# Sharing the start-up one-hot construction between VectorE and ScalarE, with the ScalarE start-up sequence rearranged

A Trainium2 kernel in raw Bass, reviewed for correctness before it was run.

## The reference

~~~python
import numpy as np
import jax
import jax.numpy as jnp
def _softmax(x, axis=-1):
    return jax.nn.softmax(x, axis=axis)
def _gelu(x):
    return jax.nn.gelu(x, approximate=True)
def _silu(x):
    return jax.nn.silu(x)
def _sigmoid(x):
    return jax.nn.sigmoid(x)
def _layernorm(x, axis=-1, eps=1e-05):
    m = jnp.mean(x, axis=axis, keepdims=True)
    v = jnp.var(x, axis=axis, keepdims=True)
    return (x - m) / jnp.sqrt(v + eps)
def _scatter_add(tgt, idx, src, axis=0):
    return tgt.at[idx].add(src)
def _segment_sum(src, seg, n):
    return jax.ops.segment_sum(src, seg, n)
kernel_name = 'mk_dlrm_tower_d1_rec_r8_55f27a'
def setup_inputs(seed: int=0):
    np.random.seed(seed)
    _w = jnp.asarray
    def _rec_inputs():
        import jax
        import jax.numpy as jnp
        _tk = jax.random.key(seed)
        ids = jnp.stack([jax.random.randint(jax.random.fold_in(_tk, 200 + f), (2048,), 0, v, jnp.int32) for f, v in enumerate([1000, 1000, 12500, 1000, 1250, 125000, 1250, 12500, 1000, 1250, 12500, 1000, 12500, 1000, 1250, 1000, 1250, 12500, 1000, 12500, 1000, 1250, 12500, 1250, 1000, 1000])], axis=1)
        tbl_0 = 0.05 * jax.random.normal(jax.random.fold_in(_tk, 500 + 0), (1000, 128), jnp.float32)
        tbl_1 = 0.05 * jax.random.normal(jax.random.fold_in(_tk, 500 + 1), (1000, 128), jnp.float32)
        tbl_2 = 0.05 * jax.random.normal(jax.random.fold_in(_tk, 500 + 2), (12500, 128), jnp.float32)
        tbl_3 = 0.05 * jax.random.normal(jax.random.fold_in(_tk, 500 + 3), (1000, 128), jnp.float32)
        tbl_4 = 0.05 * jax.random.normal(jax.random.fold_in(_tk, 500 + 4), (1250, 128), jnp.float32)
        tbl_5 = 0.05 * jax.random.normal(jax.random.fold_in(_tk, 500 + 5), (125000, 128), jnp.float32)
        tbl_6 = 0.05 * jax.random.normal(jax.random.fold_in(_tk, 500 + 6), (1250, 128), jnp.float32)
        tbl_7 = 0.05 * jax.random.normal(jax.random.fold_in(_tk, 500 + 7), (12500, 128), jnp.float32)
        tbl_8 = 0.05 * jax.random.normal(jax.random.fold_in(_tk, 500 + 8), (1000, 128), jnp.float32)
        tbl_9 = 0.05 * jax.random.normal(jax.random.fold_in(_tk, 500 + 9), (1250, 128), jnp.float32)
        tbl_10 = 0.05 * jax.random.normal(jax.random.fold_in(_tk, 500 + 10), (12500, 128), jnp.float32)
        tbl_11 = 0.05 * jax.random.normal(jax.random.fold_in(_tk, 500 + 11), (1000, 128), jnp.float32)
        tbl_12 = 0.05 * jax.random.normal(jax.random.fold_in(_tk, 500 + 12), (12500, 128), jnp.float32)
        tbl_13 = 0.05 * jax.random.normal(jax.random.fold_in(_tk, 500 + 13), (1000, 128), jnp.float32)
        tbl_14 = 0.05 * jax.random.normal(jax.random.fold_in(_tk, 500 + 14), (1250, 128), jnp.float32)
        tbl_15 = 0.05 * jax.random.normal(jax.random.fold_in(_tk, 500 + 15), (1000, 128), jnp.float32)
        tbl_16 = 0.05 * jax.random.normal(jax.random.fold_in(_tk, 500 + 16), (1250, 128), jnp.float32)
        tbl_17 = 0.05 * jax.random.normal(jax.random.fold_in(_tk, 500 + 17), (12500, 128), jnp.float32)
        tbl_18 = 0.05 * jax.random.normal(jax.random.fold_in(_tk, 500 + 18), (1000, 128), jnp.float32)
        tbl_19 = 0.05 * jax.random.normal(jax.random.fold_in(_tk, 500 + 19), (12500, 128), jnp.float32)
        tbl_20 = 0.05 * jax.random.normal(jax.random.fold_in(_tk, 500 + 20), (1000, 128), jnp.float32)
        tbl_21 = 0.05 * jax.random.normal(jax.random.fold_in(_tk, 500 + 21), (1250, 128), jnp.float32)
        tbl_22 = 0.05 * jax.random.normal(jax.random.fold_in(_tk, 500 + 22), (12500, 128), jnp.float32)
        tbl_23 = 0.05 * jax.random.normal(jax.random.fold_in(_tk, 500 + 23), (1250, 128), jnp.float32)
        tbl_24 = 0.05 * jax.random.normal(jax.random.fold_in(_tk, 500 + 24), (1000, 128), jnp.float32)
        tbl_25 = 0.05 * jax.random.normal(jax.random.fold_in(_tk, 500 + 25), (1000, 128), jnp.float32)
        _rk = jax.random.fold_in(_tk, 7)
        r_dense_proj = -0.000520686 + 1.00062 * jax.random.normal(jax.random.fold_in(_rk, 101), (2048, 128), jnp.float32)
        W_top1 = 0.0405887 * jax.random.normal(jax.random.fold_in(_tk, 801), (607, 512), jnp.float32)
        W_top2 = 0.0441942 * jax.random.normal(jax.random.fold_in(_tk, 802), (512, 256), jnp.float32)
        W_top3 = 0.0625 * jax.random.normal(jax.random.fold_in(_tk, 803), (256, 1), jnp.float32)
        b_top1 = jnp.zeros((512,), jnp.float32)
        b_top2 = jnp.zeros((256,), jnp.float32)
        return (r_dense_proj, ids, tbl_0, tbl_1, tbl_2, tbl_3, tbl_4, tbl_5, tbl_6, tbl_7, tbl_8, tbl_9, tbl_10, tbl_11, tbl_12, tbl_13, tbl_14, tbl_15, tbl_16, tbl_17, tbl_18, tbl_19, tbl_20, tbl_21, tbl_22, tbl_23, tbl_24, tbl_25, W_top1, b_top1, W_top2, b_top2, W_top3)
    r_dense_proj, ids, tbl_0, tbl_1, tbl_2, tbl_3, tbl_4, tbl_5, tbl_6, tbl_7, tbl_8, tbl_9, tbl_10, tbl_11, tbl_12, tbl_13, tbl_14, tbl_15, tbl_16, tbl_17, tbl_18, tbl_19, tbl_20, tbl_21, tbl_22, tbl_23, tbl_24, tbl_25, W_top1, b_top1, W_top2, b_top2, W_top3 = _rec_inputs()
    def _L0_rec_setup():
        import jax, jax.numpy as jnp
        import numpy as np
        key = jax.random.key(seed)
        k1, k2 = jax.random.split(key)
        B, N_SPARSE, D = (2048, 26, 128)
        dense_proj = jax.random.normal(k1, (B, D), dtype=jnp.float32)
        sparse_embs = jax.random.normal(k2, (B, N_SPARSE, D), dtype=jnp.float32)
        return {'dense_proj': dense_proj, 'sparse_embs': sparse_embs}
    _L0_rec_all = _L0_rec_setup()
    _L0_rec_in = {k: v for k, v in _L0_rec_all.items() if k in ()}
    del _L0_rec_all
    return {'r_dense_proj': r_dense_proj, 'ids': ids, 'tbl_0': tbl_0, 'tbl_1': tbl_1, 'tbl_2': tbl_2, 'tbl_3': tbl_3, 'tbl_4': tbl_4, 'tbl_5': tbl_5, 'tbl_6': tbl_6, 'tbl_7': tbl_7, 'tbl_8': tbl_8, 'tbl_9': tbl_9, 'tbl_10': tbl_10, 'tbl_11': tbl_11, 'tbl_12': tbl_12, 'tbl_13': tbl_13, 'tbl_14': tbl_14, 'tbl_15': tbl_15, 'tbl_16': tbl_16, 'tbl_17': tbl_17, 'tbl_18': tbl_18, 'tbl_19': tbl_19, 'tbl_20': tbl_20, 'tbl_21': tbl_21, 'tbl_22': tbl_22, 'tbl_23': tbl_23, 'tbl_24': tbl_24, 'tbl_25': tbl_25, 'W_top1': W_top1, 'b_top1': b_top1, 'W_top2': W_top2, 'b_top2': b_top2, 'W_top3': W_top3}
def reference(r_dense_proj, ids, tbl_0, tbl_1, tbl_2, tbl_3, tbl_4, tbl_5, tbl_6, tbl_7, tbl_8, tbl_9, tbl_10, tbl_11, tbl_12, tbl_13, tbl_14, tbl_15, tbl_16, tbl_17, tbl_18, tbl_19, tbl_20, tbl_21, tbl_22, tbl_23, tbl_24, tbl_25, W_top1, b_top1, W_top2, b_top2, W_top3):
    import jax
    import jax.numpy as jnp
    def _L0_rec_ref(dense_proj, sparse_embs):
        import jax, jax.numpy as jnp
        import numpy as np
        all_vecs = jnp.concatenate([dense_proj[:, None, :], sparse_embs], axis=1)
        n = all_vecs.shape[1]
        interactions = jnp.einsum('bnd,bmd->bnm', all_vecs, all_vecs)
        rows, cols = np.triu_indices(n, k=1)
        interact_flat = interactions[:, rows, cols]
        return jnp.concatenate([dense_proj, interact_flat], axis=1)
    e = jnp.stack([tbl_0[ids[:, 0]], tbl_1[ids[:, 1]], tbl_2[ids[:, 2]], tbl_3[ids[:, 3]], tbl_4[ids[:, 4]], tbl_5[ids[:, 5]], tbl_6[ids[:, 6]], tbl_7[ids[:, 7]], tbl_8[ids[:, 8]], tbl_9[ids[:, 9]], tbl_10[ids[:, 10]], tbl_11[ids[:, 11]], tbl_12[ids[:, 12]], tbl_13[ids[:, 13]], tbl_14[ids[:, 14]], tbl_15[ids[:, 15]], tbl_16[ids[:, 16]], tbl_17[ids[:, 17]], tbl_18[ids[:, 18]], tbl_19[ids[:, 19]], tbl_20[ids[:, 20]], tbl_21[ids[:, 21]], tbl_22[ids[:, 22]], tbl_23[ids[:, 23]], tbl_24[ids[:, 24]], tbl_25[ids[:, 25]]], axis=1)
    z = _L0_rec_ref(r_dense_proj, e)
    z = z.reshape(z.shape[0], -1)
    h = jnp.concatenate([z, r_dense_proj], axis=1)
    h = jnp.maximum(h @ W_top1 + b_top1, 0.0)
    h = jnp.maximum(h @ W_top2 + b_top2, 0.0)
    y = h @ W_top3
    return y
_drawn_inputs = setup_inputs
def setup_inputs(seed=0):
    import zlib
    import numpy as np
    out = dict(_drawn_inputs(seed))
    spreads = {'b_top1': (0.0, 0.1), 'b_top2': (0.0, 0.1)}
    factors = {}
    for name, (base, spread) in spreads.items():
        noise = np.random.default_rng([zlib.crc32(name.encode()), seed]).standard_normal(out[name].shape)
        drawn = base * np.exp(spread * noise) if base else spread * noise
        out[name] = jnp.asarray(drawn.astype(out[name].dtype))
    for name, factor in factors.items():
        out[name] = (out[name] * factor).astype(out[name].dtype)
    return out
~~~

## The kernel before

This version passed the check below.

~~~python
from contextlib import ExitStack
import numpy as np
import concourse.bass as bass
from concourse import mybir
F32 = mybir.dt.float32
F32R = mybir.dt.float32r
I32 = mybir.dt.int32
ACT = mybir.ActivationFunctionType
ALU = mybir.AluOpType
P = 128
D = 128
TABLES = 26
VECS = TABLES + 1
LOOKUPS = 10
LOOK_ROWS = 1000
LOOK_K = 125
LOOK_CH = LOOK_ROWS // LOOK_K
UNIT_CH = LOOK_CH // 2
LOAD_K = LOOK_K // 16 * 16
RAWS = 4
SLOTS = 5
TURN_UNIT = SLOTS - 1
GATHERS = TABLES - LOOKUPS
ROWS = GATHERS
ROW = 28
HALF = ROW // 2
FOLD = HALF - 1
QUAD = 32
Y_PARTS = P // QUAD
PAIRS = VECS * (VECS - 1) // 2
CHUNKS = 3
CHUNK = PAIRS // CHUNKS
GROUP = 4
GROUPS = GATHERS // GROUP
HALF_GATHERS = GATHERS // 2
HALF_GROUPS = HALF_GATHERS // GROUP
DUOS = LOOKUPS // 2
DUO_BANK = (2, 0, 1, 0, 1)
DUO_BACK = (5, 3, 3, 2, 2)
EARLY = 4
PARTS = 4
GRAM_PARTS = tuple(QUAD * n // PARTS for n in range(PARTS + 1))
H1, H2 = 512, 256
def pair_rows(fields):
    vector = [0] + [1 + f for f in fields]
    rows = []
    for i in range(FOLD):
        for p in range(VECS):
            a, b = (p, i + HALF) if p < i + HALF else (i, p - FOLD)
            a, b = sorted((vector[a], vector[b]))
            rows.append(a * VECS - a * (a + 1) // 2 + b - a - 1)
    return np.array(rows)
def build(nc, dense_rows, ids, look_ids, tables, look_tables, w1_dense, w1_pairs, b1, w2, b2, w3,
          fold_mask, identity, row_numbers, out):
    batch = dense_rows.shape[1]
    tiles = batch // P
    pairs = tiles // 2
    assert tiles % 2 == 0 and pairs >= 3 and len(tables) == GATHERS and GROUPS == 4
    PAIR = 2 * P
    with ExitStack() as ctx:
        def sb(name, shape, dt=F32):
            return ctx.enter_context(nc.sbuf_tensor(name, shape, dt))
        def psum(name, shape):
            return ctx.enter_context(nc.psum_tensor(name, shape, F32))
        def sem(name):
            return ctx.enter_context(nc.semaphore(name))
        ids_sb = sb("ids_sb", [P, tiles, GATHERS], I32)
        vecs = [sb(f"vecs{j}", [P, ROWS, D]) for j in range(2)]
        vecs_both = sb("vecs_T", [D, 2, P, ROW])
        vecs_T = [vecs_both[:, j, :, :] for j in range(2)]
        raw = [sb(f"raw{k}", [P, LOOK_CH * D]) for k in range(RAWS)]
        look_hi = sb("look_hi", [LOOK_K, LOOKUPS, LOOK_CH, D], F32R)
        look_lo = sb("look_lo", [LOOK_K, LOOKUPS, LOOK_CH, D], F32R)
        assert LOOKUPS % 2 == 0 and LOOKUPS % SLOTS == 0
        STEP_IDS = LOOKUPS // 2
        step_ids = [sb(f"step_ids{a}", [P, STEP_IDS, PAIR], I32) for a in range(2)]
        onehot = sb("onehot", [LOOK_K, SLOTS, UNIT_CH, PAIR], F32R)
        looked = sb("looked", [D, LOOKUPS, PAIR])
        row_no = sb("row_no", [P, LOOK_CH])
        gram_rows = sb("gram_rows", [P, 2, FOLD, QUAD])
        pair_rows_sb = sb("pair_rows_sb", [P, PAIRS])
        block_ip = pair_rows_sb[:, :].rearrange("p (i m) -> p i m", i=FOLD)
        dense_new = sb("dense_new", [D, PAIR])
        dense_T = sb("dense_T", [D, PAIR])
        pairs_T = sb("pairs_T", [P, CHUNKS, PAIR])
        h1_T = raw[3][:, 0:H1 // P * PAIR].rearrange("p (c b) -> p c b", c=H1 // P)
        h2_T = raw[0][:, 0:H2 // P * PAIR].rearrange("p (c b) -> p c b", c=H2 // P)
        y_rows = raw[1][:, 0:PAIR // Y_PARTS]
        w1_sb = sb("w1_sb", [P, 1 + CHUNKS, H1])
        w2_sb = sb("w2_sb", [P, H1 // P, H2])
        b2_sb = sb("b2_sb", [P, H2 // P])
        w3_sb = sb("w3_sb", [P, H2 // P, QUAD])
        ident = sb("ident", [P, P])
        mask = sb("mask", [P, FOLD, FOLD], I32)
        look_odd = psum("look_odd", [D, 512])
        vec_act = [psum(f"vec_act{j}", [P, GROUP, P]) for j in range(2)]
        gram = psum("gram", [P, QUAD, QUAD])
        small = psum("small", [P, 512])
        hid1 = psum("hid1", [P, 2, PAIR])
        look_bank = psum("look_ps", [D, 512])
        hid1_bank = hid1[:, :, :].rearrange("p o b -> p (o b)")
        look_ps = [look_bank[:, :], look_odd[:, :], hid1_bank]
        pairs_ps = small[:, 0:CHUNKS * P].rearrange("p (c b) -> p c b", c=CHUNKS)
        hid2 = hid1
        y_ps = small[:, 0:PAIR // Y_PARTS]
        pairs_end = look_bank[:, 0:CHUNKS * P].rearrange("p (c b) -> p c b", c=CHUNKS)
        gram_banks = gram[:, :, :].rearrange("p g n -> p (g n)")
        vec_banks = [bank[:, :, :].rearrange("p v b -> p (v b)") for bank in vec_act]
        hid1_end = [look_bank[:, 0:PAIR], gram_banks[:, 0:PAIR], gram_banks[:, 512:512 + PAIR], vec_banks[0][:, 0:PAIR]]
        hid2_end = [small[:, 0:PAIR], vec_banks[1][:, 0:PAIR]]
        y_ends = [hid1[:, 0, 0:PAIR // Y_PARTS], look_odd[:, 0:PAIR // Y_PARTS]]
        def raw_table(f):
            return raw[f % RAWS][0:LOOK_K, :].rearrange("p (c d) -> p c d", c=LOOK_CH)
        w1_dense_raw = raw[LOOKUPS % RAWS][:, 0:2 * H1].rearrange("p (c n) -> p c n", c=2)
        tile_ids_in, ids_in = sem("tile_ids_in"), sem("ids_in")
        dense_new_in, dense_in = sem("dense_new_in"), sem("dense_in")
        gathered = [[sem(f"gathered{j}_{h}") for h in range(2)] for j in range(2)]
        first_ids_in = sem("first_ids_in")
        step_ids_in = [sem(f"step_ids_in{a}") for a in range(2)]
        table_in = [sem(f"table_in{n}") for n in range(LOOKUPS)]
        table_high, table_split = sem("table_high"), sem("table_split")
        w1_dense_in = sem("w1_dense_in")
        onehot_made, onehot_used, looked_up = sem("onehot_made"), sem("onehot_used"), sem("looked_up")
        early_merged, late_merged = sem("early_merged"), sem("late_merged")
        fold_begun = sem("fold_begun")
        ident_in, weights_in, mask_in, row_no_in = sem("ident_in"), sem("weights_in"), sem("mask_in"), sem("row_no_in")
        dve_set, w1d_summed = sem("dve_set"), sem("w1d_summed")
        turned, copied = sem("turned"), sem("copied")
        dense_placed = sem("dense_placed")
        gram_ready, gram_turned = sem("gram_ready"), sem("gram_turned")
        half_turned, half_copied, folded = sem("half_turned"), sem("half_copied"), sem("folded")
        pairs_ready, pairs_copied = sem("pairs_ready"), sem("pairs_copied")
        h1_ready, h1_copied = sem("h1_ready"), sem("h1_copied")
        h2_ready, h2_copied = sem("h2_ready"), sem("h2_copied")
        y_ready, y_copied, y_out = sem("y_ready"), sem("y_copied"), sem("y_out")
        def at(n):
            return bass.ds(n * P, P)
        def positive(n):
            return not isinstance(n, int) or n > 0
        FIRST_TURN, SECOND_TURN = 6, 4
        def q_bank(j, q):
            return q % 2
        def units(a):
            return [(i, (a * LOOKUPS + i) // 2, (a * LOOKUPS + i) % 2) for i in range(LOOKUPS)]
        with nc.Block() as block:
            @block.sync
            def _(sp):
                def load_dense_new(pair):
                    if positive(pair):
                        sp.wait_ge(dense_placed, 2 * pair)
                    sp.dma_start(dense_new[:, :], dense_rows[:, bass.ds(pair * PAIR, PAIR)]).then_inc(dense_new_in, 16)
                def load_dense(pair):
                    if positive(pair):
                        sp.wait_ge(h1_ready, 2 * pair)
                    sp.dma_start(dense_T[:, :], dense_rows[:, bass.ds(pair * PAIR, PAIR)]).then_inc(dense_in, 16)
                def load_step(s, a, pair, tables=slice(0, STEP_IDS), loaded=None):
                    if positive(s - 1):
                        sp.wait_ge(onehot_made, LOOKUPS * (s - 1))
                    count = (tables.stop - tables.start) * PAIR
                    src = look_ids[a, bass.ds(pair * STEP_IDS * PAIR + tables.start * PAIR, count)]
                    sp.dma_start(step_ids[a][:, tables, :].rearrange("p f b -> p (f b)"),
                                 src.unsqueeze(0).broadcast_to([P, count])).then_inc(loaded or step_ids_in[a], 16)
                def load_table(f):
                    if f >= RAWS:
                        sp.wait_ge(table_split, f - RAWS + 1)
                    src = look_tables[f].rearrange("(p c) d -> p c d", c=LOOK_CH)
                    for rows in (slice(0, LOAD_K), slice(LOAD_K, LOOK_K)):
                        sp.dma_start(raw_table(f)[rows], src[rows]).then_inc(table_in[f], 16)
                def load_weight(dst, src):
                    sp.dma_start(dst, src).then_inc(weights_in, 16)
                sp.dma_start(ids_sb[:, 0, :], ids[:, 0, :]).then_inc(tile_ids_in, 16)
                sp.dma_start(row_no[:, :], row_numbers).then_inc(row_no_in, 16)
                load_step(0, 0, 0, slice(0, 1), first_ids_in)
                sp.dma_start(ids_sb[:, 1:tiles, :], ids[:, 1:tiles, :]).then_inc(ids_in, 16)
                load_table(0)
                load_step(0, 0, 0, slice(1, STEP_IDS))
                load_table(1)
                sp.dma_start(ident[:, :], identity).then_inc(ident_in, 16)
                load_dense_new(0)
                load_table(2)
                load_step(1, 1, 0)
                load_table(3)
                for f in range(4, LOOKUPS):
                    load_table(f)
                load_dense(0)
                load_step(2, 0, 1)
                sp.dma_start(mask[:, :, :].rearrange("p i q -> p (i q)"), fold_mask).then_inc(mask_in, 16)
                load_weight(b2_sb[:, :], b2)
                load_weight(w3_sb[:, :, :].rearrange("p c n -> p (c n)"), w3)
                load_weight(w1_sb[0:CHUNK, 1:3, :], w1_pairs[0:2 * CHUNK, :].rearrange("(c k) n -> k c n", k=CHUNK))
                load_weight(w1_sb[0:CHUNK, 3, :], w1_pairs[2 * CHUNK:3 * CHUNK, :])
                load_weight(w1_sb[CHUNK:CHUNK + 1, 3, :], b1)
                load_weight(w2_sb[:, :, :], w2.rearrange("(c k) n -> k c n", k=P))
                sp.wait_ge(table_split, LOOKUPS - RAWS + 1)
                sp.dma_start(w1_dense_raw, w1_dense.rearrange("(c k) n -> k c n", k=D)).then_inc(w1_dense_in, 16)
                load_step(3, 1, 1)
                load_dense_new(1)
                with sp.Fori(2, pairs) as r:
                    load_step(2 * r, 0, r)
                    load_step(2 * r + 1, 1, r)
                    load_dense(r - 1)
                    load_dense_new(r)
                load_dense(pairs - 1)
                sp.wait_ge(y_out, 16 * (pairs + 1))
            @block.gpsimd
            def _(pool):
                def gather(t):
                    j = t % 2
                    if t >= 2:
                        pool.wait_ge(turned, GROUPS * (t - 1))
                    for k in range(GATHERS):
                        nc.gpsimd.indirect_dma_start(
                            out=vecs[j][:, k, :], out_offset=None, in_=tables[k],
                            in_offset=bass.IndirectOffsetOnAxis(ap=ids_sb[:, t, k:k + 1], axis=0),
                        ).then_inc(gathered[j][k // HALF_GATHERS], 16)
                pool.wait_ge(tile_ids_in, 16)
                gather(0)
                pool.wait_ge(ids_in, 16)
                for t in range(1, tiles):
                    gather(t)
            @block.tensor
            def _(pe):
                def turn_group(t, j, q):
                    n = GROUPS * t + q
                    if positive(n - 1):
                        pe.wait_ge(copied, n - 1)
                    for v in range(GROUP):
                        last = nc.tensor.transpose(vec_act[q_bank(j, q)][:, v, :], vecs[j][:, q * GROUP + v, :],
                                                   ident[:, :])
                    last.then_inc(turned, 1)
                def rows_in(j, pair, half):
                    pe.wait_ge(gathered[j][half], 16 * HALF_GATHERS * (pair + 1))
                def turn_half(t, j, pair, half):
                    rows_in(j, pair, half)
                    for q in range(HALF_GROUPS) if half == 0 else range(HALF_GROUPS, GROUPS):
                        turn_group(t, j, q)
                def look_up(s, a, pair, i):
                    _, f, half = units(a)[i]
                    duo = f // 2
                    bank = look_ps[DUO_BANK[duo]][:, f % 2 * PAIR:(f % 2 + 1) * PAIR]
                    if isinstance(pair, int) and pair == 0 and half == 0:
                        pe.wait_ge(table_split, f + 1)
                    pe.wait_ge(onehot_made, LOOKUPS * s + i + 1)
                    if half == 0 and f % 2 == 0 and positive(DUOS * pair + duo + 1 - DUO_BACK[duo]):
                        pe.wait_ge(looked_up, DUOS * pair + duo + 1 - DUO_BACK[duo])
                    if half == 0 and f == 0 and positive(pair - 2):
                        pe.wait_ge(h2_copied, pair - 1)
                    for c in range(UNIT_CH):
                        ch = half * UNIT_CH + c
                        nc.tensor.matmul(bank, look_hi[:, f, ch, :], onehot[:, i % SLOTS, c, :],
                                         start=ch == 0, stop=False)
                        last = nc.tensor.matmul(bank, look_lo[:, f, ch, :], onehot[:, i % SLOTS, c, :],
                                                start=False, stop=ch == LOOK_CH - 1)
                    last.then_inc(onehot_used, 1)
                def pairs_out(t, j, pair, bank=pairs_ps):
                    pe.wait_ge(folded, t + 1)
                    if positive(t):
                        pe.wait_ge(pairs_copied, t)
                    if j == 0 and positive(pair - 1):
                        pe.wait_ge(y_copied, pair)
                    for c in range(CHUNKS):
                        last = nc.tensor.transpose(
                            bank[0:CHUNK, c, :],
                            pair_rows_sb[:, c * CHUNK:(c + 1) * CHUNK], ident[:, :])
                    last.then_inc(pairs_ready, 1)
                def layer1_operands(o):
                    cols = slice(o * P, (o + 1) * P)
                    operands = [(w1_sb[:, 0, cols], dense_T[:, :])]
                    for c in range(CHUNKS):
                        k = CHUNK + (c == CHUNKS - 1)
                        operands.append((w1_sb[0:k, 1 + c, cols], pairs_T[0:k, c, :]))
                    return operands
                def layer2_operand(o, c):
                    return w2_sb[:, c, o * P:(o + 1) * P], h1_T[:, c, :]
                def layer1(m, half, look=True):
                    if half == 0:
                        pe.wait_ge(pairs_copied, 2 * m + 2)
                        pe.wait_ge(dense_in, 16 * (m + 1))
                        if positive(m):
                            pe.wait_ge(h2_copied, m + 1)
                        if look:
                            pe.wait_ge(looked_up, DUOS * (m + 2) + 1)
                    if half == 1:
                        pe.wait_ge(h1_copied, 2 * m + 1)
                    for o in range(2):
                        for c, operand in enumerate(layer1_operands(2 * half + o)):
                            last = nc.tensor.matmul(hid1[:, o, :], *operand, start=c == 0, stop=c == CHUNKS)
                    last.then_inc(h1_ready, 1)
                def layer2(m, *halves):
                    for o in halves or range(H2 // P):
                        if o == 0:
                            pe.wait_ge(h1_copied, 2 * m + 2)
                        for c in range(H1 // P):
                            last = nc.tensor.matmul(hid2[:, o, :], *layer2_operand(o, c),
                                                    start=c == 0, stop=c == H1 // P - 1)
                        if o == H2 // P - 1:
                            last.then_inc(h2_ready, 1)
                def layer3_parts(bank):
                    for c in range(H2 // P):
                        for g in range(Y_PARTS):
                            last = nc.tensor.matmul(bank[g * QUAD:(g + 1) * QUAD, :], w3_sb[:, c, :],
                                                    h2_T[:, c, g * PAIR // Y_PARTS:(g + 1) * PAIR // Y_PARTS],
                                                    start=c == 0, stop=c == H2 // P - 1)
                    return last
                def layer3(m, bank=y_ps):
                    pe.wait_ge(h2_copied, m + 2)
                    if bank is y_ps:
                        pe.wait_ge(pairs_copied, 2 * m + 3)
                    layer3_parts(bank).then_inc(y_ready, 1)
                def gram_part(j, part):
                    for g in range(GRAM_PARTS[part], GRAM_PARTS[part + 1]):
                        for s in range(P // QUAD):
                            v = vecs_T[j][:, s * QUAD + g, :]
                            last = nc.tensor.matmul(
                                gram[s * QUAD:s * QUAD + VECS, g, 0:2 * FOLD], v[:, 0:VECS],
                                v.rearrange("d (h n) -> d h n", h=2)[:, :, 0:FOLD], start=True, stop=True)
                    return last
                def wait_for_vecs(t, j, pair):
                    pe.wait_ge(copied, GROUPS * (t + 1))
                    pe.wait_ge(dense_placed, t + 1)
                    if j == 0:
                        pe.wait_ge(looked_up, DUOS * (pair + 1))
                        if positive(pair):
                            pe.wait_ge(early_merged, pair)
                    elif positive(pair):
                        pe.wait_ge(late_merged, 2 * pair)
                    if positive(t):
                        pe.wait_ge(gram_turned, t)
                def gram_first(t, j, pair):
                    wait_for_vecs(t, j, pair)
                    gram_part(j, 0)
                    gram_part(j, 1)
                def gram_second(j):
                    gram_part(j, 2)
                    gram_part(j, 3).then_inc(gram_ready, 1)
                def tile(t, j, pair, first=False, mlp=True):
                    n, k, ahead = t + 1, 1 - j, pair + j
                    def unit(i):
                        look_up(t + 2, j, pair + 1, i)
                    if mlp and j == 1:
                        layer1(pair - 1, 1)
                    rows_in(k, ahead, 0)
                    unit(0)
                    turn_group(n, k, 0)
                    unit(1)
                    turn_group(n, k, 1)
                    if not first:
                        pairs_out(t - 1, j, pair)
                    unit(2)
                    unit(3)
                    unit(4)
                    if not mlp:
                        gram_first(t, j, pair)
                    if mlp and j == 1:
                        layer2(pair - 1)
                    unit(5)
                    rows_in(k, ahead, 1)
                    turn_group(n, k, 2)
                    unit(6)
                    turn_group(n, k, 3)
                    unit(7)
                    if mlp and j == 0:
                        layer1(pair - 1, 0)
                    unit(8)
                    if mlp:
                        gram_first(t, j, pair)
                        gram_second(j)
                    if mlp and j == 1:
                        layer3(pair - 1)
                    unit(9)
                    if not mlp:
                        gram_second(j)
                pe.wait_ge(dve_set, 3)
                for i in range(LOOKUPS):
                    if i == FIRST_TURN:
                        pe.wait_ge(ident_in, 16)
                        turn_half(0, 0, 0, 0)
                    look_up(0, 0, 0, i)
                for i in range(LOOKUPS):
                    if i == SECOND_TURN:
                        turn_half(0, 0, 0, 1)
                    look_up(1, 1, 0, i)
                tile(0, 0, 0, first=True, mlp=False)
                tile(1, 1, 0, mlp=False)
                pe.wait_ge(w1d_summed, 1)
                pe.wait_ge(weights_in, 6 * 16)
                with pe.Fori(1, pairs - 1) as r:
                    tile(2 * r, 0, r)
                    tile(2 * r + 1, 1, r)
                last = tiles - 1
                gram_first(last - 1, 0, pairs - 1)
                pairs_out(last - 2, 0, pairs - 1)
                layer1(pairs - 2, 0, look=False)
                gram_second(0)
                turn_half(last, 1, pairs - 1, 0)
                turn_half(last, 1, pairs - 1, 1)
                layer1(pairs - 2, 1)
                gram_first(last, 1, pairs - 1)
                pairs_out(last - 1, 1, pairs - 1, bank=pairs_end)
                layer2(pairs - 2, 0)
                gram_second(1)
                layer2(pairs - 2, 1)
                pe.wait_ge(dense_in, 16 * pairs)
                pe.wait_ge(pairs_copied, last)
                end_ops = [layer1_operands(o) for o in range(H1 // P)]
                for o in (0, 3):
                    nc.tensor.matmul(hid1_end[o], *end_ops[o][0], start=True, stop=False)
                pe.wait_ge(gram_turned, tiles)
                for o in (1, 2):
                    nc.tensor.matmul(hid1_end[o], *end_ops[o][0], start=True, stop=False)
                layer3(pairs - 2, y_ends[0])
                pairs_out(last, 1, pairs)
                pe.wait_ge(pairs_copied, tiles)
                for o in range(H1 // P):
                    for c in range(1, 1 + CHUNKS):
                        end = nc.tensor.matmul(hid1_end[o], *end_ops[o][c], start=False, stop=c == CHUNKS)
                    end.then_inc(h1_ready, 1)
                pe.wait_ge(y_copied, pairs)
                for c, o in ((0, 0), (0, 1), (1, 0), (1, 1), (2, 0), (3, 0), (2, 1), (3, 1)):
                    if o == 0:
                        pe.wait_ge(h1_copied, 2 * (pairs - 1) + c + 1)
                    end = nc.tensor.matmul(hid2_end[o], *layer2_operand(o, c), start=c == 0, stop=c == H1 // P - 1)
                    if c == H1 // P - 1:
                        end.then_inc(h2_ready, 1)
                pe.wait_ge(h2_copied, pairs + 2)
                layer3_parts(y_ends[1]).then_inc(y_ready, 1)
            def copy_group(engine_copy, bank, j, q):
                lo = 1 + q * GROUP
                return engine_copy(vecs_T[j][:, :, lo:lo + GROUP], bank[:, :, :].rearrange("d v b -> d b v"))
            @block.vector
            def _(dve):
                def turn(t):
                    dve.wait_ge(gram_ready, t + 1)
                    nc.vector.transpose(gram_rows[:, :, :, :].rearrange("p h n m -> p (h n m)"),
                                        gram[:, :, 0:2 * FOLD].rearrange("p g n -> p n g")).then_inc(gram_turned, 1)
                    dve.wait_ge(gram_turned, t + 1)
                    if positive(t):
                        dve.wait_ge(pairs_ready, t)
                    nc.vector.tensor_copy(block_ip, gram_rows[:, 1, :, 0:VECS]).then_inc(half_copied, 1)
                    dve.wait_ge(half_copied, t + 1)
                    dve.sem_inc(fold_begun, 1)
                    nc.vector.copy_predicated(block_ip[:, :, HALF:VECS], mask[:, :, :],
                                              gram_rows[:, 0, :, 1:HALF]).then_inc(folded, 1)
                def make_unit(s, a, i, f, half):
                    if positive(LOOKUPS * s + i + 1 - SLOTS):
                        dve.wait_ge(onehot_used, LOOKUPS * s + i + 1 - SLOTS)
                    for c in range(UNIT_CH):
                        ch = half * UNIT_CH + c
                        last = nc.vector.tensor_scalar(
                            onehot[:, i % SLOTS, c, :], step_ids[a][0:LOOK_K, f - a * LOOKUPS // 2, :],
                            row_no[0:LOOK_K, ch:ch + 1], None, ALU.is_equal)
                    last.then_inc(onehot_made, 1)
                def take_low(f):
                    dve.wait_ge(table_high, f + 1)
                    nc.vector.tensor_tensor(look_lo[:, f, :, :], raw_table(f), look_hi[:, f, :, :].bitcast(F32),
                                            ALU.subtract).then_inc(table_split, 1)
                def tile(t, j, pair, first=False, look=True):
                    made = units(j)
                    def unit(i):
                        if look:
                            make_unit(t + 2, j, *made[i])
                    if look:
                        dve.wait_ge(step_ids_in[j], 16 * (pair + 2))
                    for i in range(TURN_UNIT):
                        unit(i)
                    if not first:
                        turn(t - 1)
                    for i in range(TURN_UNIT, LOOKUPS):
                        unit(i)
                nc.vector.memset(gram[:, 0:16, :], 0.0).then_inc(dve_set, 1)
                nc.vector.memset(gram[:, 16:32, :], 0.0).then_inc(dve_set, 1)
                nc.vector.memset(pairs_T[96:P, CHUNKS - 1, :], 1.0).then_inc(dve_set, 1)
                dve.wait_ge(row_no_in, 16)
                dve.wait_ge(first_ids_in, 16)
                for s in range(2):
                    for i, f, half in units(s):
                        if i == 2 * (1 - s):
                            dve.wait_ge(step_ids_in[s], 16)
                        make_unit(s, s, i, f, half)
                        if half == 1:
                            take_low(f)
                tile(0, 0, 0, first=True)
                dve.wait_ge(mask_in, 16)
                tile(1, 1, 0)
                dve.wait_ge(w1_dense_in, 16)
                nc.vector.tensor_tensor(w1_sb[:, 0, :], w1_dense_raw[:, 0, :], w1_dense_raw[:, 1, :],
                                        ALU.add).then_inc(w1d_summed, 1)
                with dve.Fori(1, pairs - 1) as r:
                    tile(2 * r, 0, r)
                    tile(2 * r + 1, 1, r)
                last = tiles - 1
                turn(last - 2)
                dve.wait_ge(folded, last - 1)
                turn(last - 1)
                def turn_half(h):
                    return nc.vector.transpose(gram_rows[:, h, :, :].rearrange("p n m -> p (n m)"),
                                               gram[:, :, h * FOLD:(h + 1) * FOLD].rearrange("p g n -> p n g"))
                dve.wait_ge(gram_ready, tiles)
                dve.wait_ge(folded, last)
                turn_half(1).then_inc(half_turned, 1)
                turn_half(0).then_inc(gram_turned, 1)
                dve.wait_ge(gram_turned, tiles)
                dve.wait_ge(half_copied, tiles)
                dve.sem_inc(fold_begun, 1)
                nc.vector.copy_predicated(block_ip[:, :, HALF:VECS], mask[:, :, :],
                                          gram_rows[:, 0, :, 1:HALF]).then_inc(folded, 1)
            @block.scalar
            def _(act):
                def copy(t, j, q):
                    act.wait_ge(turned, GROUPS * t + q + 1)
                    copy_group(nc.scalar.copy, vec_act[q_bank(j, q)], j, q).then_inc(copied, 1)
                def place_dense(t, j, pair):
                    act.wait_ge(dense_new_in, 16 * (pair + 1))
                    nc.scalar.copy(vecs_T[j][:, :, 0], dense_new[:, j * P:(j + 1) * P]).then_inc(dense_placed, 1)
                def copy_pairs(t, j, bank=pairs_ps):
                    act.wait_ge(pairs_ready, t + 1)
                    nc.scalar.copy(pairs_T[0:CHUNK, :, j * P:(j + 1) * P], bank[0:CHUNK, :, :]).then_inc(pairs_copied, 1)
                def relu1(m, half):
                    act.wait_ge(h1_ready, 2 * m + half + 1)
                    nc.scalar.activation(h1_T[:, 2 * half:2 * half + 2, :], hid1[:, :, :], ACT.Relu).then_inc(h1_copied, 1)
                def relu2(m):
                    act.wait_ge(h2_ready, m + 1)
                    nc.scalar.activation(h2_T[:, 0, :], hid2[:, 0, :], ACT.Relu, bias=b2_sb[:, 0:1])
                    nc.scalar.activation(h2_T[:, 1, :], hid2[:, 1, :], ACT.Relu,
                                         bias=b2_sb[:, 1:2]).then_inc(h2_copied, 1)
                def result(m, bank=y_ps):
                    act.wait_ge(y_ready, m + 1)
                    act.wait_ge(y_out, 16 * (m + 1))
                    nc.scalar.copy(y_rows, bank).then_inc(y_copied, 1)
                    act.wait_ge(y_copied, m + 2)
                    act.dma_start(out[bass.ds(m * Y_PARTS, Y_PARTS), :], y_rows[0:P:QUAD, :]).then_inc(y_out, 16)
                def take_looked(s, a, pair, i):
                    _, f, half = units(a)[i]
                    if half == 0 or f % 2 == 0:
                        return
                    duo, lo = f // 2, f - 1
                    bank = look_ps[DUO_BANK[duo]]
                    tables = bank.rearrange("d (v j b) -> d v j b", v=2, j=2)
                    act.wait_ge(onehot_used, LOOKUPS * s + i + 1)
                    if isinstance(pair, int) and pair == 0:
                        nc.scalar.copy(vecs_both[:, :, :, 1 + ROWS + lo:1 + ROWS + f + 1].rearrange("d j b v -> d v j b"),
                                       tables).then_inc(looked_up, 1)
                    elif f < EARLY:
                        if f == 1 and positive(pair - 1):
                            act.wait_ge(early_merged, pair - 1)
                            act.wait_ge(late_merged, 2 * pair - 3)
                        nc.scalar.copy(looked[:, lo:f + 1, :].rearrange("d v b -> d (v b)"), bank).then_inc(looked_up, 1)
                    else:
                        if f == EARLY + 1 and positive(pair - 1):
                            act.wait_ge(late_merged, 2 * (pair - 1))
                        nc.scalar.copy(vecs_T[0][:, :, 1 + ROWS + lo:1 + ROWS + f + 1].rearrange("d b v -> d v b"),
                                       tables[:, :, 0, :])
                        nc.scalar.copy(looked[:, lo:f + 1, P:PAIR], tables[:, :, 1, :]).then_inc(looked_up, 1)
                def merge(j, pair, early):
                    fs = slice(0, EARLY) if early else slice(EARLY, LOOKUPS)
                    act.wait_ge(looked_up, DUOS * pair + fs.stop // 2)
                    done = early_merged if j == 0 else late_merged
                    nc.scalar.copy(vecs_T[j][:, :, 1 + ROWS + fs.start:1 + ROWS + fs.stop].rearrange("d b v -> d v b"),
                                   looked[:, fs, j * P:(j + 1) * P]).then_inc(done, 1)
                def tile(t, j, pair, first=False, mlp=True, look=True):
                    n, k = t + 1, 1 - j
                    def unit(i):
                        if look:
                            take_looked(t + 2, j, pair + 1, i)
                    if mlp and j == 1:
                        relu1(pair - 1, 1)
                    copy(n, k, 0)
                    copy(n, k, 1)
                    if not first:
                        copy_pairs(t - 1, 1 - j)
                    place_dense(n, k, pair + j)
                    if j == 0 and not first:
                        merge(1, pair, True)
                    if j == 1:
                        merge(0, pair + 1, True)
                    unit(1)
                    unit(3)
                    copy(n, k, 2)
                    unit(5)
                    copy(n, k, 3)
                    if j == 0 and not first:
                        merge(1, pair, False)
                    unit(7)
                    if mlp and j == 0:
                        relu1(pair - 1, 0)
                    if mlp and j == 1:
                        relu2(pair - 1)
                    unit(9)
                    if mlp and j == 1:
                        result(pair - 1)
                def take_high(f):
                    act.wait_ge(table_in[f], 2 * 16)
                    nc.scalar.copy(look_hi[:, f, :, :], raw_table(f)).then_inc(table_high, 1)
                act.sem_inc(y_out, 16)
                act.sem_inc(h2_copied, 1)
                act.sem_inc(y_copied, 1)
                ahead = LOOKUPS // 2
                for k in range(ahead):
                    take_high(k)
                for s in range(2):
                    for i, f, half in units(s):
                        if s == 0 and i == FIRST_TURN:
                            for q in range(HALF_GROUPS):
                                copy(0, 0, q)
                            place_dense(0, 0, 0)
                        if s == 1 and i == SECOND_TURN:
                            for q in range(HALF_GROUPS, GROUPS):
                                copy(0, 0, q)
                        take_looked(s, s, 0, i)
                        if half == 1 and f + ahead < LOOKUPS:
                            take_high(f + ahead)
                tile(0, 0, 0, first=True, mlp=False)
                act.wait_ge(dve_set, 3)
                act.wait_ge(weights_in, 6 * 16)
                tile(1, 1, 0, mlp=False)
                with act.Fori(1, pairs - 1) as r:
                    tile(2 * r, 0, r)
                    tile(2 * r + 1, 1, r)
                last = tiles - 1
                copy_pairs(last - 2, 1)
                merge(1, pairs - 1, True)
                merge(1, pairs - 1, False)
                place_dense(last, 1, pairs - 1)
                relu1(pairs - 2, 0)
                for q in range(GROUPS):
                    copy(last, 1, q)
                relu1(pairs - 2, 1)
                copy_pairs(last - 1, 0, pairs_end)
                relu2(pairs - 2)
                act.wait_ge(half_turned, 1)
                act.wait_ge(pairs_ready, last)
                nc.scalar.copy(block_ip, gram_rows[:, 1, :, 0:VECS]).then_inc(half_copied, 1)
                copy_pairs(last, 1)
                result(pairs - 2, y_ends[0])
                for o in range(H1 // P):
                    act.wait_ge(h1_ready, 2 * (pairs - 1) + o + 1)
                    nc.scalar.activation(h1_T[:, o, :], hid1_end[o], ACT.Relu).then_inc(h1_copied, 1)
                for o in range(H2 // P):
                    act.wait_ge(h2_ready, pairs - 1 + o + 1)
                    nc.scalar.activation(h2_T[:, o, :], hid2_end[o], ACT.Relu, bias=b2_sb[:, o:o + 1]).then_inc(h2_copied, 1)
                result(pairs - 1, y_ends[1])
def kernel(**inputs):
    import concourse.bacc as bacc
    from concourse.bass_utils import run_bass_kernel_spmd
    nc = bacc.Bacc("TRN2", target_bir_lowering=False, num_devices=1)
    w1 = np.asarray(inputs["W_top1"])
    dense = np.ascontiguousarray(np.asarray(inputs["r_dense_proj"]).T)
    ids = np.asarray(inputs["ids"])
    small = [f for f in range(TABLES) if inputs[f"tbl_{f}"].shape[0] == LOOK_ROWS][:LOOKUPS]
    large = [f for f in range(TABLES) if f not in small]
    arrays = {
        "dense": dense,
        "ids": np.ascontiguousarray(ids[:, large].reshape(-1, P, GATHERS).transpose(1, 0, 2)),
        "look_ids": np.ascontiguousarray(ids[:, small].T.reshape(2, LOOKUPS // 2, -1, 2 * P).transpose(0, 2, 1, 3)
                                         .reshape(2, -1)),
        "w1_dense": np.ascontiguousarray(np.concatenate([w1[0:D], w1[D + PAIRS:]], axis=0)),
        "w1_pairs": np.ascontiguousarray(w1[D:D + PAIRS][pair_rows(large + small)]),
        "b1": np.ascontiguousarray(np.asarray(inputs["b_top1"]).reshape(1, H1)),
        "w2": np.ascontiguousarray(inputs["W_top2"]),
        "b2": np.ascontiguousarray(np.asarray(inputs["b_top2"]).reshape(H2 // P, P).T),
        "w3": np.ascontiguousarray(np.pad(np.asarray(inputs["W_top3"]).reshape(H2 // P, P).T[:, :, None],
                                          ((0, 0), (0, 0), (0, QUAD - 1))).reshape(P, -1)),
        "fold_mask": np.ascontiguousarray(np.broadcast_to(
            np.triu(np.ones((FOLD, FOLD), np.int32)).reshape(1, -1), (P, FOLD * FOLD))),
        "identity": np.eye(P, dtype=np.float32),
        "row_numbers": np.arange(P * LOOK_CH, dtype=np.float32).reshape(P, LOOK_CH),
    }
    for f in range(TABLES):
        arrays[f"tbl_{f}"] = np.ascontiguousarray(inputs[f"tbl_{f}"])
    ap = {name: nc.dram_tensor(name, a.shape, mybir.dt.from_np(a.dtype), kind="ExternalInput").ap()
          for name, a in arrays.items()}
    out = nc.dram_tensor("y", (dense.shape[1] * Y_PARTS // (2 * P), 2 * P // Y_PARTS), F32, kind="ExternalOutput").ap()
    build(nc, ap["dense"], ap["ids"], ap["look_ids"], [ap[f"tbl_{f}"] for f in large],
          [ap[f"tbl_{f}"] for f in small], ap["w1_dense"], ap["w1_pairs"], ap["b1"], ap["w2"], ap["b2"],
          ap["w3"], ap["fold_mask"], ap["identity"], ap["row_numbers"], out)
    r = run_bass_kernel_spmd(nc, [arrays], core_ids=[0])
    return np.ascontiguousarray(r.results[0]["y"]).reshape(dense.shape[1], 1)
~~~

## The change

Before the first tile, VectorE builds twenty one-hot units of four chunks each, and it also splits the ten lookup tables. The change gives the last chunk of each start-up unit to ScalarE, which forms Relu(1 - |row - id|) from two activations and uses two unused rows of `looked` as scratch. The ScalarE start-up order becomes one loop over tables that interleaves these chunks with `take_high`, the first group copies and the first lookup evacuations. New semaphores `distance_made` and `last_made` order the new work for TensorE and for the id reloads.

~~~diff
--- before.py
+++ after.py
@@ -120,8 +120,9 @@
         table_in = [sem(f"table_in{n}") for n in range(LOOKUPS)]
         table_high, table_split = sem("table_high"), sem("table_split")
         w1_dense_in = sem("w1_dense_in")
         onehot_made, onehot_used, looked_up = sem("onehot_made"), sem("onehot_used"), sem("looked_up")
+        distance_made, last_made = sem("distance_made"), sem("last_made")
         early_merged, late_merged = sem("early_merged"), sem("late_merged")
         fold_begun = sem("fold_begun")
         ident_in, weights_in, mask_in, row_no_in = sem("ident_in"), sem("weights_in"), sem("mask_in"), sem("row_no_in")
         dve_set, w1d_summed = sem("dve_set"), sem("w1d_summed")
@@ -155,8 +156,10 @@
                     sp.dma_start(dense_T[:, :], dense_rows[:, bass.ds(pair * PAIR, PAIR)]).then_inc(dense_in, 16)
                 def load_step(s, a, pair, tables=slice(0, STEP_IDS), loaded=None):
                     if positive(s - 1):
                         sp.wait_ge(onehot_made, LOOKUPS * (s - 1))
+                    if isinstance(s, int) and s in (2, 3):
+                        sp.wait_ge(last_made, LOOKUPS * (s - 1))
                     count = (tables.stop - tables.start) * PAIR
                     src = look_ids[a, bass.ds(pair * STEP_IDS * PAIR + tables.start * PAIR, count)]
                     sp.dma_start(step_ids[a][:, tables, :].rearrange("p f b -> p (f b)"),
                                  src.unsqueeze(0).broadcast_to([P, count])).then_inc(loaded or step_ids_in[a], 16)
@@ -246,8 +249,10 @@
                     if half == 0 and f == 0 and positive(pair - 2):
                         pe.wait_ge(h2_copied, pair - 1)
                     for c in range(UNIT_CH):
                         ch = half * UNIT_CH + c
+                        if isinstance(pair, int) and pair == 0 and c == UNIT_CH - 1:
+                            pe.wait_ge(last_made, LOOKUPS * s + i + 1)
                         nc.tensor.matmul(bank, look_hi[:, f, ch, :], onehot[:, i % SLOTS, c, :],
                                          start=ch == 0, stop=False)
                         last = nc.tensor.matmul(bank, look_lo[:, f, ch, :], onehot[:, i % SLOTS, c, :],
                                                 start=False, stop=ch == LOOK_CH - 1)
@@ -440,12 +445,12 @@
                     dve.wait_ge(half_copied, t + 1)
                     dve.sem_inc(fold_begun, 1)
                     nc.vector.copy_predicated(block_ip[:, :, HALF:VECS], mask[:, :, :],
                                               gram_rows[:, 0, :, 1:HALF]).then_inc(folded, 1)
-                def make_unit(s, a, i, f, half):
+                def make_unit(s, a, i, f, half, chunks=UNIT_CH):
                     if positive(LOOKUPS * s + i + 1 - SLOTS):
                         dve.wait_ge(onehot_used, LOOKUPS * s + i + 1 - SLOTS)
-                    for c in range(UNIT_CH):
+                    for c in range(chunks):
                         ch = half * UNIT_CH + c
                         last = nc.vector.tensor_scalar(
                             onehot[:, i % SLOTS, c, :], step_ids[a][0:LOOK_K, f - a * LOOKUPS // 2, :],
                             row_no[0:LOOK_K, ch:ch + 1], None, ALU.is_equal)
@@ -475,9 +480,9 @@
                 for s in range(2):
                     for i, f, half in units(s):
                         if i == 2 * (1 - s):
                             dve.wait_ge(step_ids_in[s], 16)
-                        make_unit(s, s, i, f, half)
+                        make_unit(s, s, i, f, half, UNIT_CH - 1)
                         if half == 1:
                             take_low(f)
                 tile(0, 0, 0, first=True)
                 dve.wait_ge(mask_in, 16)
@@ -593,23 +598,44 @@
                     nc.scalar.copy(look_hi[:, f, :, :], raw_table(f)).then_inc(table_high, 1)
                 act.sem_inc(y_out, 16)
                 act.sem_inc(h2_copied, 1)
                 act.sem_inc(y_copied, 1)
-                ahead = LOOKUPS // 2
-                for k in range(ahead):
-                    take_high(k)
-                for s in range(2):
-                    for i, f, half in units(s):
-                        if s == 0 and i == FIRST_TURN:
-                            for q in range(HALF_GROUPS):
-                                copy(0, 0, q)
-                            place_dense(0, 0, 0)
-                        if s == 1 and i == SECOND_TURN:
-                            for q in range(HALF_GROUPS, GROUPS):
-                                copy(0, 0, q)
-                        take_looked(s, s, 0, i)
-                        if half == 1 and f + ahead < LOOKUPS:
-                            take_high(f + ahead)
+                def make_last(n):
+                    f, half = n // 2, n % 2
+                    if n == 2:
+                        act.wait_ge(step_ids_in[0], 16)
+                    if n == LOOKUPS:
+                        act.wait_ge(step_ids_in[1], 16)
+                    if n >= SLOTS:
+                        act.wait_ge(onehot_used, n + 1 - SLOTS)
+                    if n >= 2:
+                        act.wait_ge(last_made, n - 1)
+                    ch = half * UNIT_CH + UNIT_CH - 1
+                    distance = looked[0:LOOK_K, n % 2, :]
+                    nc.scalar.activation(distance, step_ids[f // STEP_IDS][0:LOOK_K, f % STEP_IDS, :], ACT.Abs,
+                                         bias=row_no[0:LOOK_K, ch:ch + 1], scale=-1.0).then_inc(distance_made, 1)
+                    act.wait_ge(distance_made, n + 1)
+                    nc.scalar.activation(onehot[:, n % SLOTS, UNIT_CH - 1, :], distance, ACT.Relu,
+                                         bias=1.0, scale=-1.0).then_inc(last_made, 1)
+                def take_first(duo):
+                    n = 4 * duo + 3
+                    take_looked(n // LOOKUPS, n // LOOKUPS, 0, n % LOOKUPS)
+                act.wait_ge(row_no_in, 16)
+                act.wait_ge(first_ids_in, 16)
+                for f in range(LOOKUPS):
+                    make_last(2 * f)
+                    make_last(2 * f + 1)
+                    take_high(f)
+                    if f == 3:
+                        for q in range(HALF_GROUPS):
+                            copy(0, 0, q)
+                        place_dense(0, 0, 0)
+                    if f == 7:
+                        for q in range(HALF_GROUPS, GROUPS):
+                            copy(0, 0, q)
+                    if f % 2 == 1 and f >= 3:
+                        take_first(f // 2 - 1)
+                take_first(DUOS - 1)
                 tile(0, 0, 0, first=True, mlp=False)
                 act.wait_ge(dve_set, 3)
                 act.wait_ge(weights_in, 6 * 16)
                 tile(1, 1, 0, mlp=False)
~~~

## The check

The check is the build for the chip, then a run in the instruction-level simulator with its race detector on. The run must end, and the outputs must be finite and agree with the reference within bounds. The ways it can end:

A. it passes
B. a data race: two accesses to the same memory (SBUF, PSUM or DRAM) that nothing orders, a PSUM bank conflict among them
C. a semaphore race: a wait that different increments can meet, or an increment or clear that is not ordered with a wait and can change what the wait sees
D. deadlock or hang: instructions wait on each other for ever, whether the build finds the cycle, the simulator stops, or the run times out
E. NaN or inf turns up in an output or on the way
F. wrong values: finite, but they differ from the reference by more than the check allows
G. a read of memory that was never written or still holds another tile's data, or an access out of bounds
H. the build refuses the kernel: no space, an operand or instruction that the hardware rules do not allow, or a check of the builder such as low-precision accumulation
I. the chip stops the program with an error

## The review, before the run

**Indices.** Unit n = 10*s + i has f = n // 2 and half = n % 2, which matches `units(a)`. `step_ids[f // STEP_IDS]` at `f % STEP_IDS` equals VectorE's `f - a * LOOKUPS // 2`. The slot `n % SLOTS` equals `i % SLOTS` because 10 is a multiple of 5. The chunk `ch = half * UNIT_CH + UNIT_CH - 1` is 3 or 7, exactly what VectorE skips with `chunks` = 3.

**onehot.** VectorE writes chunks 0–2 and ScalarE chunk 3, so the bytes are disjoint.
- TensorE waits `last_made >= LOOKUPS * s + i + 1` before its c = 3 matmuls, for integer pair 0 only. Those are the twenty split units; `tile(0…)` and `tile(1…)` call `look_up` with pair 1.
- ScalarE reuses a slot after `onehot_used >= n + 1 - SLOTS`.
- At unit 20 VectorE writes chunk 3 again. It waits `onehot_used >= 16`, so TensorE has finished unit 15 and had already waited for `last_made` 16.

**Scratch in `looked`.** Rows 0 and 1 alternate.
- Relu n waits `distance_made >= n + 1`, which covers the same-engine read after write.
- Abs n waits `last_made >= n - 1`, so Relu n-2 has finished reading.
- Pair 0 evacuations go to `vecs_both`. The first later write to these rows is `take_looked(2, 0, 1, 1)`, behind `onehot_used >= 22`. TensorE reached that only after `last_made` 20.

**step_ids.** ScalarE waits `first_ids_in` for f = 0, `step_ids_in[0]` at n = 2 and `step_ids_in[1]` at n = 10. `load_step(2…)` and `load_step(3…)` now also wait for `last_made` 10 and 20, so neither reload overtakes ScalarE's reads. No later id DMA can help meet the two 16-count waits. Loop loads need no such wait because only VectorE reads ids there.

**Deadlock, the main risk of the reorder.**
- `make_last(2f+1)` needs TensorE to finish unit 2f-4. That unit needs `table_split` f-1, hence `take_high(f-2)`, and ScalarE has already issued it.
- At f = 3 the copies wait `turned` 1 and 2, which follow units 0–5. Those units need `take_high(0..2)` and `last_made` 6, both earlier in ScalarE's order.
- `take_first` at f = 3, 5, 7, 9 takes duos 0–3, needing `onehot_used` 4, 8, 12 and 16. At f = 9, twenty last chunks and ten `take_high` are issued, so 16 is reachable.
- TensorE at unit 12 needs `looked_up` 2 (done at f = 5). At unit 16 it needs 3 (done at f = 7).
- At f = 7 the copies wait `turned` 3 and 4, after unit 13. Unit 13 needs `take_high(6)` and `last_made` 14, both done. `turn_group` there needs `copied` 1 and 2, from f = 3.
- Table loads wait `table_split` f-3. SP reaches `load_step(2…)` without needing work that waits on it.

**PSUM.** `looked_up` still counts 1–5 in duo order. Bank 0 (duos 1, 3) and bank 1 (duos 2, 4) keep their `DUO_BACK` waits. The `vec_act` banks keep theirs through `copied`.

**Numerics.** Ids and row numbers are below 1024 and exact in fp32. The distance is 0 or at least 1, so Relu gives exactly 1 or 0, and both survive float32r. The Trainium skill (ScalarE: Activation LUTs) gives scale and bias before the function, fp32 compute, and relu and abs as filler in every table set.

**Uninitialised reads.** Scratch is written on 125 partitions and read on the same 125. `row_no_in` is awaited before `row_no` is used as a bias.

**Least trusted place.** The two activations themselves: an int32 input to Abs, and the literal `bias=1.0` on a builder that had so far seen only default or tensor biases. The skill page allows immediate or per-partition biases. The float32r output already has a precedent in `take_high`, though through a copy.

Chances: A 88%, B 3%, C 1%, D 2%, E 0.5%, F 1.5%, G 0.5%, H 3%, I 0.5%.

Forecast: A.

## The result

The version passed the check. It also gave the right result on a Trainium2 chip.

## An earlier try

An earlier version of this change failed with a data race:

~~~text
RaceCondition: Single-core race (core 0)
WRITE(step_ids1) without proper synchronization with prior op READ(step_ids1) which is Activation instruction #56, but this WRITE is only synchronized with Activation instructions through #53. The current op is SDMA packets on HWDGE queue of SP (qSPDynamicHW) engines 0,1,2,3,4,5,6,7,8,9,10,11,12,13,14,15 (#38 on engine 0).
Prior Instruction I-3260 : ACT Activation wait:S[last_made]>=18 out=[dt.float32@looked_set+256:[[2560, 125], [1, 256]]] in=[dt.int32@step_ids1_set+1024:[[1280, 125], [1, 256]], dt.float32@row_no_set+7:[[8, 125], [1, 1]], -1, 0] func=ActivationFunctionType.Abs  update:S[distance_made]++1
Current Instruction I-99 :  SP DMACopy wait:S[onehot_made]>=20 out=[dt.int32@step_ids1_set:[[1280, 128], [1, 1280]]] in=[dt.int32@look_ids_set+11520:[[0, 128], [1, 1280]]] queue=qSPDynamicHW mode=Copy oob_is_err=True cce_op=AluOpType.bypass single_packet=False ant_dge_precooked=True  update:S[step_ids_in1]+=16
~~~

From that version to this one:

~~~diff
--- before.py
+++ after.py
@@ -157,6 +157,8 @@
                 def load_step(s, a, pair, tables=slice(0, STEP_IDS), loaded=None):
                     if positive(s - 1):
                         sp.wait_ge(onehot_made, LOOKUPS * (s - 1))
+                    if isinstance(s, int) and s in (2, 3):
+                        sp.wait_ge(last_made, LOOKUPS * (s - 1))
                     count = (tables.stop - tables.start) * PAIR
                     src = look_ids[a, bass.ds(pair * STEP_IDS * PAIR + tables.start * PAIR, count)]
                     sp.dma_start(step_ids[a][:, tables, :].rearrange("p f b -> p (f b)"),
~~~

## Which parts matter

Each of these was run through the same check:

- the change without its part at lines 159 to 159 (from `count = (tables.stop - tables.start) * PAIR`) of the kernel before: failed with a data race ("RaceCondition: Single-core race (core 0) / WRITE(step_ids1) without proper synchronization with prior op READ(step_ids1) which is Activation instruction #56, but this WRITE is only synchronized with Activation instructions through #53. The current op is SDMA packets on HWDGE queue of SP (qSPDynamicHW) engines 0,1,2,3,4,5,6,7,8,9,10,11,12,13,14,15 (#38 on engine 0). / Prior Instruction I-3260 : ACT Activation wait:S[last_made]>=18 out=[dt.float32@looked_set+256:[[2560, 125], [1, 256]]] in=[dt.int32@step_ids1_set+1024:[[1280, 125], [1, 256]], dt.float32@ro")
- the change without its part at lines 597 to 611 (from `ahead = LOOKUPS // 2`) of the kernel before: deadlocked ("DeadlockException: Deadlock detected! / simulate(): machine quiescent with 49 timeline(s) still parked — deadlock: /   core 0 I-254: parked on SemWait { wait: SyncWait { sync_type: semaphore, id: 138, ant_name: Some("turned"), wait_mode: sem_ge_imm, wait_value: Some(4), wait_reg: None }, receive_overhead_ns: 8 }")

## Why

The riskiest place is the reload of the id buffers. Before the change only VectorE read `step_ids`, so `sp.wait_ge(onehot_made, LOOKUPS * (s - 1))` was enough. Now ScalarE's Abs reads them too, on its own schedule.

The earlier try and the run without SP's added wait both show the gap. The prior instruction in the report waits `S[last_made]>=18`, reads `step_ids1_set+1024` (table 4 at 256 ids each) and `row_no_set+7`. That is the Abs of n = 19.

The report says the write was ordered only through Activation instruction #53. Each `f` issues four instructions for `make_last` and one for `take_high`, so f = 0 to 8 give 45. The copies, `place_dense` and `take_first` add 4 at f = 3, 1 at f = 5 and 3 at f = 7. That makes 53, and the last is `take_high(8)`.

VectorE explains this figure. Its twentieth `onehot_made` comes after `take_low(8)`, which waits `table_high` 9, and before `take_low(9)`. So 20 reached `take_high(8)` but not the Abs of n = 19, three instructions later at #56.

With `sp.wait_ge(last_made, LOOKUPS * (s - 1))`, the reload for s = 3 waits for Relu 19. That Relu waits `distance_made` 20, so the Abs has finished.

For s = 2 the code has another order already. `load_table(9)` sits earlier in SP's code and waits `table_split` 6, hence `take_high(5)`, which follows `make_last(11)`. Dropping only the s = 2 half was not run.

The handoff to TensorE holds because all twenty start-up units have a producer. The run that kept the old ScalarE start-up had none, and it deadlocked. TensorE's first unit waits `last_made` 1 at c = 3, and this comes before any `turn_half` in its code. With no increment it stays there.

The printed timeline waits `turned` 4. By code that is Pool's `gather(2)`: ScalarE's old loop would stop sooner, at `onehot_used` 4 in `take_looked`, before the copy that waits `turned` 4. Only one of the 49 timelines is printed, so this assignment rests on reading.

The order of the new ScalarE loop also matters. At f = 7 its copies wait `turned` 3 and 4, which TensorE gives after unit 13. Unit 12 waits `looked_up` 2, which `take_first(1)` supplies at f = 5, earlier in ScalarE's code. Were `take_first` one duo later, `take_first(1)` would come at f = 7, after those copies. ScalarE and TensorE would then wait on each other (not run).

SP's new waits close no cycle. `load_step(2, …)` waits `last_made` 10 only after all ten table loads and `load_step(1, 1, 0)` are issued, and these are all the DMA data that the remaining last chunks need, directly or through TensorE's progress, apart from the gathers, `ident`, `row_no` and `dense_new`, which are issued independently or earlier.

Inside `make_last`, `distance_made` orders the Relu after the Abs, `last_made` n - 1 frees the scratch row, and `onehot_used` n + 1 - `SLOTS` frees the slot. Removing any of these, or TensorE's `last_made` wait, was not run. By reading, each removal would leave the two accesses without that direct order.

By the arithmetic the values are exact: ids and row numbers are small integers, so |row - id| is 0 or at least 1, and Relu(1 - d) is 1 or 0. The simulator run stayed within the check's bounds and the chip run gave the right result, which is consistent with this.

## On a chip

A simulator pass leaves open whether the silicon's Abs and Relu give exactly 0 and 1 from an int32 input; the Trainium skill (ScalarE: Activation LUTs) gives those functions a budget of 1 ULP. The reported Trainium2 run gave the right result, which shows the outcome was good enough on these inputs, not that each one-hot value was exact. That other timings on a chip would behave alike rests on the semaphore lines in the code, not on any run shown.

## The review in hindsight

The forecast was right. The deciding step was "`load_step(2…)` and `load_step(3…)` now also wait for `last_made` 10 and 20, so neither reload overtakes ScalarE's reads"; the run without that wait raced on `step_ids1`.

The deadlock trace was also sound: it placed the `take_first` that supplies `looked_up` 2 at f = 5, before the copies at f = 7, and named which `looked_up` values units 12 and 16 need.

There is one real slip. The review says the first later write to the scratch rows is "`take_looked(2, 0, 1, 1)`, behind `onehot_used >= 22`". For i = 1, f is 0, and `if half == 0 or f % 2 == 0: return` leaves without writing. The first writer is i = 3, behind `onehot_used` 24. The conclusion stands, since 24 also lies beyond `last_made` 20.

The review did not separate the two reloads. The one for s = 2 was already ordered through `table_split` 6; the one for s = 3 was not.

## What to carry to other kernels

When part of an engine's work moves to a second engine, list every buffer the moved instructions read and find each later overwrite. The old wait on the first engine's semaphore does not by itself cover those reads, and an indirect order may reach only some of them: here it stopped three instructions short. Check also that every new wait has a producer for each unit it counts, since the run without the new producer deadlocked and the one printed wait was on `turned`, not on the semaphore that had no producer.
